# A change to a kernel

A Trainium2 kernel in raw Bass. Each change is traced through the code before it is run; then its result is given, and at the end why.

## The inputs

From the reference program:

~~~python
kernel_name = 'mk_metaformer_d4_conv_nchw512_r4_8f98a1'
~~~

The reference program's inputs, by name, type and shape:

~~~text
x: float32 [2, 128, 48, 48]
L0_conv_gn_w: float32 [128]
L0_conv_gn_b: float32 [128]
L0_conv_qkv_w: float32 [384, 128, 3, 3]
L0_conv_qkv_b: float32 [384]
L0_conv_scale: float32 [8]
L0_conv_out_w: float32 [128, 128, 3, 3]
L0_conv_out_b: float32 [128]
L0_ffn_gate_w: float32 [128, 8]
L0_ffn_w1: float32 [8, 128, 512]
L0_ffn_b1: float32 [8, 512]
L0_ffn_w2: float32 [8, 512, 128]
L0_ffn_b2: float32 [8, 128]
L0_ffn_ln_g: float32 [128]
L0_ffn_ln_b: float32 [128]
L1_conv_Wq: float32 [16, 128]
L1_conv_bq: float32 [16]
L1_conv_Wk: float32 [16, 128]
L1_conv_bk: float32 [16]
L1_conv_Wv: float32 [128, 128]
L1_conv_bv: float32 [128]
L1_ffn_Wr: float32 [128, 8]
L1_ffn_br: float32 [8]
L1_ffn_W1: float32 [8, 128, 512]
L1_ffn_b1: float32 [8, 512]
L1_ffn_W2: float32 [8, 512, 128]
L1_ffn_b2: float32 [8, 128]
L2_conv_conv_w: float32 [32, 128, 1, 1]
L2_conv_conv_b: float32 [32]
L2_conv_conv_k_w: float32 [1, 2, 1, 1]
L2_conv_conv_k_b: float32 [1]
L2_conv_conv_k2_w: float32 [1, 2, 1, 1]
L2_conv_conv_k2_b: float32 [1]
L2_conv_conv_kernel_w: float32 [25, 1, 1, 1]
L2_conv_conv_kernel_b: float32 [25]
L2_conv_conv_kernel2_w: float32 [9, 1, 1, 1]
L2_conv_conv_kernel2_b: float32 [9]
L2_conv_adap_bias: float32 [32]
L2_conv_atrous_bias: float32 [32]
L2_conv_fuse_w: float32 [128, 64, 1, 1]
L2_conv_fuse_b: float32 [128]
L2_ffn_weight: float32 [128, 128]
L2_ffn_bias: float32 [128]
L3_conv_dw_w: float32 [128, 1, 3, 3]
L3_conv_dw_b: float32 [128]
L3_conv_bn1_g: float32 [128]
L3_conv_bn1_b: float32 [128]
L3_conv_bn1_m: float32 [128]
L3_conv_bn1_v: float32 [128]
L3_conv_pw_w: float32 [128, 128, 1, 1]
L3_conv_pw_b: float32 [128]
L3_conv_bn2_g: float32 [128]
L3_conv_bn2_b: float32 [128]
L3_conv_bn2_m: float32 [128]
L3_conv_bn2_v: float32 [128]
L3_ffn_router_w: float32 [128, 8]
L3_ffn_w1: float32 [8, 128, 256]
L3_ffn_w2: float32 [8, 256, 128]
L3_ffn_w3: float32 [8, 128, 256]
~~~

## The kernel

This version passes the check below. Parts that the changes do not touch are left out, as marked.

~~~python
import math
import concourse.bass as bass
from concourse import mybir
from concourse.alu_op_type import AluOpType as ALU
from contextlib import ExitStack
F32 = mybir.dt.float32
F32R = mybir.dt.float32r
BF16 = mybir.dt.bfloat16
I32 = mybir.dt.int32
ACT = mybir.ActivationFunctionType
AX = mybir.AxisListType
ds = bass.ds
B, C, H, W = 2, 128, 48, 48
ROWS = B * H
TR = 8
T = TR * W
NT = ROWS // TR
TB = H // TR
NTOK = ROWS * W
NC = NTOK // 128
CH = T // 128
# ... lines 22 to 24 left out
E = 8
QY, QX = 3, 8
WY, WX = QY + 6, QX + 6
# ... lines 28 to 36 left out
PARTS = {1: 2, 2: 3}
JUDGED = C + E
TILES = {top: (top * (NTOK // PARTS[top]) + E * 127) // 128 for top in (1, 2)}
SLOTS = {top: -(-TILES[top] // GROUP) * GROUP for top in (1, 2)}
# ... lines 41 to 58 left out
PARAMS = Params([
    ("identity", 128), ("ones", 128), ("group_mean", 128),
    ("earlier", 128), ("tile_number", SLOTS[2]), ("order", E), ("lower", E * E),
# ... lines 62 to 73 left out
class Stage:
    def __init__(self, nc, name):
        self.nc, self.name, self.sems, self.ctx = nc, name, [], ExitStack()
    def sb(self, name, shape, dt=F32):
        return self.ctx.enter_context(self.nc.sbuf_tensor(f"{self.name}_{name}", shape, dt))
    def ps(self, name, shape=(128, 512), dt=F32):
        return self.ctx.enter_context(self.nc.psum_tensor(f"{self.name}_{name}", list(shape), dt))
    def sem(self, name):
        s = self.nc.alloc_semaphore(f"{self.name}_{name}")
        self.sems.append(s)
        return s
    def __enter__(self):
        return self
    def __exit__(self, *error):
        if error[0] is None:
            self.nc.clear_and_free_semaphores(self.sems)
            self.nc.all_engine_barrier()
            self.ctx.close()
def rows48(ap):
    return ap.rearrange("p (r w) -> p r w", w=W)
def chunk(tensor, n):
    return tensor[:, :, :].rearrange("p r w -> p (r w)")[:, n * 128:(n + 1) * 128]
def along(ap, n):
# ... lines 97 to 103 stand in the diff
        stats = s.sb("stats", [128, NC, 6])
        total, apart, squared, var, shifted, inv_var = (s.sb(n, [128, NC]) for n in ("total", "apart", "squared", "var", "shifted", "inv_var"))
        scale, shift = s.sb("scale", [128, NC]), s.sb("shift", [128, NC])
        normed = [s.sb(f"normed{u}", [128, CH, C]) for u in range(HELD)]
        turned = [s.ps(f"turned{u}") for u in range(2)]
        back = [s.ps(f"back{u}") for u in range(HELD)]
        rows_turned, copied, measured, step, root_in, root_out, scale_ready = map(
            s.sem, ("rows_turned", "copied", "measured", "step", "root_in", "root_out", "scale_ready"))
        normed_by_dve, normed_by_act, turned_back, stored = map(s.sem, ("normed_by_dve", "normed_by_act", "turned_back", "stored"))
        by_dve, by_act = range(CH - 1), range(CH - 1, CH)
# ... lines 114 to 124 stand in the diff
                        last = pe.transpose(turned[t % 2][:, j * 128:(j + 1) * 128], chunk(X, t * CH + j), P("identity"))
                    last.then_inc(rows_turned, 1)
                for t in range(NT):
                    pe.wait_ge(normed_by_dve, t + 1)
                    pe.wait_ge(normed_by_act, t + 1)
                    if t >= HELD:
                        pe.wait_ge(stored, t - HELD + 1)
                    for j in range(CH):
                        last = pe.transpose(back[t % HELD][:, j * 128:(j + 1) * 128], normed[t % HELD][:, j, :], P("identity"))
                    last.then_inc(turned_back, 1)
            @block.scalar
            def _(act):
# ... lines 137 to 144 left out
                for t in range(NT + LAG):
                    if t < NT:
# ... lines 147 to 152 left out
                    k = t - LAG
                    if k >= 0:
                        act.wait_ge(turned_back, k + 1)
                        act.activation(out_tile(k), rows48(back[k % HELD][:, 0:T]), ACT.Copy).then_inc(stored, 1)
# ... lines 157 to 162 stand in the diff
                        last = dve.bn_stats(stats[:, n, :], rows[:, n, :])
                last.then_inc(measured, 1)
                dve.wait_ge(measured, 1)
                link(dve.tensor_tensor(total[:, :], stats[:, :, 1], stats[:, :, 4], ALU.add))
# ... lines 167 to 170 left out
                link(dve.tensor_scalar(shifted[:, :], squared[:, :], 1 / C, eps, ALU.mult, ALU.add))
# ... lines 172 to 189 left out
def group_norm(nc, P, XN, high, low, full, weights, weights_high, weights_low, weights_loaded, tables, tables_rounded, tables_loaded, clears, cleared):
    with Stage(nc, "gn") as s:
# ... lines 192 to 198 left out
        step, moments_ready, grouped_ready, inv_ready, rstd_ready, affine_ready, weights_split, second_ready = map(
            s.sem, ("step", "moments_ready", "grouped_ready", "inv_ready", "rstd_ready", "affine_ready", "weights_split", "second_ready"))
        side_rounded = s.sem("side_rounded")
        def inside(image, b):
            return image[:, b * PW + 1:b * PW + 1 + H, 1:1 + W]
        with nc.Block() as block:
            @block.sync
            def _(sp):
                for target, source in clears:
                    sp.dma_start(target, source).then_inc(cleared, 16)
            @block.gpsimd
            def _(pool):
                clear_padding(pool, high)
                clear_padding(pool, low)
                pool.wait_ge(tables_loaded, 32)
                for rounded in tables_rounded:
                    last = pool.memset(rounded[:, :, :].bitcast(F32), 0.0)
                last.then_inc(side_rounded, 1)
                pool.wait_ge(side_rounded, 1)
                for rounded, given in zip(tables_rounded, tables):
                    last = pool.tensor_copy(rounded[0:1 + QY + QX, :, :], given[:, :, :])
                last.then_inc(side_rounded, 1)
                pool.wait_ge(side_rounded, 2)
                pool.tensor_scalar(tables_rounded[1][0:1, :, :], P("scale", rows=1).rearrange("p (h a) -> p h a", a=1)
                                   .broadcast_to([1, NH, NQ]), -1.0, None, ALU.mult)
                pool.wait_ge(weights_split, 1)
                pool.tensor_tensor(weights_low, weights, weights_high, ALU.subtract)
            @block.vector
            def _(dve):
# ... lines 228 to 252 left out
                dve.tensor_tensor(inside(low, 1), full[:, H:2 * H, :], inside(high, 1), ALU.subtract)
            @block.tensor
            def _(pe):
                pe.wait_ge(moments_ready, 1)
                pe.matmul(grouped[:, 0:2 * B], P("group_mean"), moments[:, :, :].rearrange("p b s -> p (b s)"),
                          start=True, stop=True).then_inc(grouped_ready, 1)
            @block.scalar
            def _(act):
                act.wait_ge(weights_loaded, 32)
                act.activation(weights_high, weights, ACT.Copy).then_inc(weights_split, 1)
                act.wait_ge(inv_ready, 1)
                act.activation(rstd[:, :], inv[:, :], ACT.Sqrt).then_inc(rstd_ready, 1)
# ... lines 265 to 271 stand in the diff
    HELD = 3
    QS = 3
    with Stage(nc, "l0") as s:
        strip = [s.sb(f"strip{k}", [128, QY, W]) for k in range(2)]
        with ExitStack() as early:
            def of_early(n, shape, dt=F32):
                return early.enter_context(nc.sbuf_tensor(f"l0_{n}", shape, dt, side="right"))
# ... lines 279 to 282 left out
            parts = [of_early(f"parts{k}", [128, 2, QY * W], F32R) for k in range(2)]
# ... lines 284 to 294 left out
        scores = [s.ps(f"scores{u}") for u in range(2)]
# ... lines 296 to 298 left out
        conv_ready, conv_used, skipped, step = map(s.sem, ("conv_ready", "conv_used", "skipped", "step"))
        squared, summed, inv_ready, factor_ready, scaled = (
            [s.sem(f"{n}{m}") for m in range(2)] for n in ("squared", "summed", "inv_ready", "factor_ready", "scaled"))
        prepared, weights_rounded, weights_split = map(s.sem, ("prepared", "weights_rounded", "weights_split"))
        zeroed = [s.sem(f"zeroed{k}") for k in range(QS)]
        queries_loaded = [s.sem(f"queries_loaded{k}") for k in range(QS)]
        parts_rounded, parts_split, keys_rounded, keys_split, values_staged = map(
            s.sem, ("parts_rounded", "parts_split", "keys_rounded", "keys_split", "values_staged"))
        scored, exped, v_turned, v_ready, mixed_ready, sums_inverted, own_ready, normed_ready, o_turned, o_stored, strip_rounded, strip_split = map(
            s.sem, ("scored", "exped", "v_turned", "v_ready", "mixed_ready", "sums_inverted", "own_ready", "normed_ready",
                    "o_turned", "o_stored", "strip_rounded", "strip_split"))
        out_ready, out_used, out_step = map(s.sem, ("out_ready", "out_used", "out_step"))
        images = (Q, K, V)
        END = 12 * 6.2 + 2.0
        def x_ready(engine, n):
            engine.wait_ge(out_used, n + 1)
        OC, STEPS = 6.2, 3
# ... lines 316 to 318 left out
        def send_paced(engine, move):
            if move == 0:
                engine.wait_ge(out_step, STEPS * 7)
        following, loads = follow(Lead(judge_at, 2, (OC * 7 - 0.2, OC * 11 - 0.2), 2, END, 0, OC * 7 + 1.0, 1.3), x_ready, send_paced)
# ... lines 323 to 333 left out
        def windows(image, n):
            at = n % UPS * 2
            first, second = (min(max(bx * QX - 3, 0), W - WX) for bx in (at, at + 1))
# ... lines 337 to 348 left out
        with nc.Block() as block:
            @block.sync
            def _(sp):
                for k in range(STRIPS):
                    if k < QS:
                        sp.wait_ge(zeroed[k], 1)
                    else:
                        sp.wait_ge(scored, (k - QS + 1) * UPS)
                    sp.wait_ge(parts_split, k + 1)
                    for h in range(NH):
                        part = slice(h * DH, (h + 1) * DH)
                        sp.dma_start(queries[k % QS][part, h, :, :].bitcast(F32), parts[k % 2][part, :, :].bitcast(F32)).then_inc(queries_loaded[k % QS], 16)
                sp.wait_ge(o_turned, UNITS)
                for target, source, arrived in loads:
                    sp.dma_start(target, source).then_inc(arrived, 16)
                following.engines.sync.run(END)
            @block.gpsimd
            def _(pool):
# ... lines 367 to 389 left out
                for m in range(2):
                    pool.wait_ge(scaled[m], NT)
# ... lines 392 to 395 left out
                for n in range(HELD, UNITS):
                    stage(n)
                    k = n // UPS
                    if n % UPS == 0 and k <= 9:
                        pool.wait_ge(weights_rounded, 1)
                        pool.tensor_tensor(wout_low[:, k - 1, :], wout[:, k - 1, :], wout_high[:, k - 1, :], ALU.subtract).then_inc(weights_split, 1)
# ... lines 402 to 409 left out
            def _(pe):
# ... lines 411 to 418 left out
                def sum_heads(m, t):
# ... lines 420 to 422 left out
                    pe.matmul(lengths[m][:, 0:T], P("same_head"), squares[m][:, :, :].rearrange("p r w -> p (r w)"), start=True, stop=True).then_inc(summed[m], 1)
# ... lines 424 to 439 left out
                def turn_values(n):
# ... lines 441 to 444 left out
                    elif n == 1:
                        pe.wait_ge(inv_ready[1], NT)
# ... lines 447 to 449 left out
                def weigh(n):
# ... lines 451 to 455 left out
                    else:
                        pe.wait_ge(conv_used, NT * 3)
# ... lines 458 to 462 left out
                def turn(n):
# ... lines 464 to 467 left out
                    for g in range(2):
                        target = turned_o[u][:, 0:2 * HG * NQ].rearrange("c (r g x) -> c r g x", g=2, x=QX)[:, :, g, :]
                        last = pe.transpose(target, normed[u][:, g, :], P("identity", rows=HG * NQ, width=HG * NQ))
                    last.then_inc(o_turned, 1)
                def convolve_out(t):
                    b, i = t // TB, t % TB
                    pe.wait_ge(strip_split, b * SPI + min(i * TR + TR, H - 1) // QY + 1)
                    if t >= 2:
                        pe.wait_ge(out_used, t - 1)
                    for k, (tap, w, x) in enumerate(out_of):
                        row = b * PW + i * TR + tap // 3
                        last = pe.matmul(rows48(scores[t % 2][:, 0:T]), w[:, tap, :], x[:, row:row + TR, tap % 3:tap % 3 + W],
                                         start=k == 0, stop=k == len(out_of) - 1)
                        if k % (len(out_of) // STEPS) == 0:
# ... lines 482 to 487 stand in the diff
                        convolve(t, c, 0, HALF)
                        if c > 0:
                            sum_heads(c - 1, t)
# ... lines 491 to 507 left out
            def _(act):
                act.preload_act_table(ACT.Sqrt)
                def evacuate(t, c):
                    act.wait_ge(conv_ready, t * 3 + c + 1)
                    act.activation(images[c][:, rows_of(t), :], rows48(conv[c][:, 0:T]), ACT.Identity, bias=P("qkv_b", first=c, width=1)).then_inc(conv_used, 1)
# ... lines 513 to 515 left out
                def round_queries(k):
# ... lines 517 to 519 left out
                    act.activation(parts[k % 2][:, 0, :], strip_of(Q, k), ACT.Copy).then_inc(parts_rounded, 1)
                def round_strip(k):
                    act.wait_ge(o_stored, (k + 1) * UPS)
                    act.activation(padded_rows(high, k), strip[k % 2][:, :, :], ACT.Copy).then_inc(strip_rounded, 1)
# ... lines 524 to 535 left out
                for n in range(UNITS):
# ... lines 537 to 540 left out
                    act.activation(probs[u][:, :, :, :].rearrange("k g p q -> k (g p q)"), scores[u][0:KEYS, 0:2 * NH * NQ], ACT.Exp).then_inc(exped, 1)
# ... lines 542 to 544 left out
                    if n == 0:
                        act.activation(wout_high, wout[:, :, :], ACT.Copy).then_inc(weights_rounded, 1)
# ... lines 547 to 554 left out
            def _(dve):
                link = Chain(dve, step)
                def square(m, t):
                    dve.wait_ge(conv_used, t * 3 + m + 1)
                    dve.tensor_tensor(squares[m][:, :, :], images[m][:, rows_of(t), :], images[m][:, rows_of(t), :], ALU.mult).then_inc(squared[m], 1)
                def invert(m, t):
                    dve.wait_ge(summed[m], t + 1)
                    link(dve.tensor_scalar(factor[m][:, :, :], rows48(lengths[m][:, 0:T]), 1e-6, None, ALU.add))
                    dve.reciprocal(factor[m][:, :, :], factor[m][:, :, :]).then_inc(inv_ready[m], 1)
                def scale(m, t):
                    dve.wait_ge(factor_ready[m], t + 1)
                    dve.tensor_tensor(images[m][:, rows_of(t), :], images[m][:, rows_of(t), :], squares[m][:, :, :], ALU.mult).then_inc(scaled[m], 1)
                def round_keys(n):
# ... lines 568 to 570 left out
                    dve.tensor_copy(held(keys[n % HELD][:, 0, :, :]), windows(K, n)).then_inc(keys_rounded, 1)
# ... lines 572 to 585 left out
                def gather(n):
                    u, k = n % 2, n // UPS
                    dve.wait_ge(o_turned, n + 1)
                    if n % UPS == 0 and k >= 2:
                        dve.wait_ge(strip_split, k - 1)
# ... lines 591 to 597 stand in the diff
                    scale(0, t)
                    if t == NT - 3:
                        dve.memset(queries[0][:, :, :, :].bitcast(F32), 0.0).then_inc(zeroed[0], 1)
                    if t == NT - 2:
# ... lines 602 to 612 left out
                def additions():
                    for t in range(NT):
                        yield OC * t + OC - 0.2
                        dve.wait_ge(out_ready, t + 1)
                        dve.scalar_tensor_tensor(X[:, rows_of(t), :], rows48(scores[t % 2][:, 0:T]), P("out_b"), X[:, rows_of(t), :], ALU.add, ALU.add).then_inc(out_used, 1)
                following.engines.vector.alongside(additions(), END)
class Programs:
    def __init__(self, *programs):
        self.due = []
        for number, program in enumerate(programs):
            self.advance(number, program)
    def advance(self, number, program):
        time = next(program, None)
        if time is not None:
            self.due.append((time, number, program))
    def run(self, until=math.inf):
        while self.due:
            entry = min(self.due, key=lambda entry: entry[0:2])
            if entry[0] >= until:
                return
            self.due.remove(entry)
            self.advance(*entry[1:])
    def alongside(self, program, until):
        for time in program:
            self.run(min(time, until))
        self.run(until)
# ... lines 639 to 642 left out
class Lead:
    def __init__(self, judge_at, parts, rank_at, banks, end, sends_from, send_at, send_gap):
        self.judge_at, self.parts, self.rank_at, self.banks, self.end = judge_at, parts, rank_at, banks, end
        self.sends_from, self.send_at, self.send_gap = sends_from, send_at, send_gap
class Mixture:
    def __init__(self, allocate, banks, engines, finish, rows_copied, slots_ready):
# ... lines 649 to 655 stand in the diff
    TP = NP // CH
    tiles = TILES[top]
    groups = SLOTS[top] // G
    HID = 256 if gated_unit else 512
    HC = HID // 128
    OWN = w_in.shape[1] // E
    SENT = 1.3 * NP * top
    COST = 1.45 if gated_unit else 1.95
    led = lead.parts if lead else 0
    turned_banks = lead.banks if lead else 2
    from_end = lead.end + 1.0 if lead else 0.0
# ... lines 667 to 675 left out
    PACED = 2 * (parts - 1) * MOVES
    first_move = lead.sends_from if lead else 0
    def begun(move):
        half = PACED // 2
# ... lines 680 to 683 left out
    def fetched_at(b, i):
        if b == parts - 1:
            return expert_at[b] + tiles * COST + 6.0 + i * SENT / TP
        return max(expert_at[b + 1] + 6.0, expert_at[0] + begun((parts - 1 + b) * MOVES + i * MOVES // TP) * COST) + 2.0
    s = Stage(nc, name)
    both = range(parts)
# ... lines 690 to 693 left out
    logits, below_peak, left, near, place, pick, peak, best, behind, summed, weight, counted = ({} for _ in range(12))
    tiles_of, starts, ends, lower, slot, slot_at, past, passed, code, codes = ({} for _ in range(10))
    x_in, xg, own, gated, h, y, turned, x_turned, pre, out = ([] for _ in range(10))
    def allocate(b, sb):
# ... lines 698 to 711 left out
        lower[b] = sb(f"{name}_lower{b}", [128, E, E])
        past[b] = sb(f"{name}_past{b}", [1, groups * G, E])
# ... lines 714 to 718 left out
    rows_turned, rows_copied, x_turned_ready, xg_ready, own_ready, pre_ready, gate_ready, h_ready, out_ready, y_ready, back_turned, added = map(
        s.sem, ("rows_turned", "rows_copied", "x_turned_ready", "xg_ready", "own_ready", "pre_ready", "gate_ready", "h_ready",
                "out_ready", "y_ready", "back_turned", "added"))
    measured, root_in, root_out, scale_ready, tokens_ready, kept_ready, picked, ranked, slots_ready, codes_ready, exp_in, exp_out, landed, mixing, step = (
# ... lines 723 to 728 stand in the diff
    def per_token(ap):
        return along(ap, E)
    def every(ap, n):
# ... lines 732 to 734 left out
    def placed(b):
        return (out[1] if apart_placed(b) else turned[0])[:, 0:(NP + 1) * E]
# ... lines 737 to 740 left out
    def expert_of(engine, b):
        held = {}
        def load(m):
            g = m // G
            if g not in held:
                held.clear()
                held[g] = engine.value_load(codes[b][0:1, ds(g, 1)], min_val=0, max_val=E ** (2 * G) - 1)
        def expert(m):
            first = next(iter(held))
            return (held[first] >> (3 * (m - first * G))) & (E - 1)
        return load, expert
    def tensor_program(pe):
        def part(b):
# ... lines 754 to 766 left out
            pe.wait_ge(rows_copied, (b + 1) * TP)
# ... lines 768 to 775 left out
            load, expert = expert_of(pe, b)
            for r in range(-2, tiles + 2):
                yield expert_at[b] + r * COST
                n = b * tiles + r
                if 0 <= r + 2 < tiles:
# ... lines 781 to 785 left out
                    pe.transpose(x_turned[n % 2][:, 0:128], x_in[g % XIN][:, a, :], P("identity")).then_inc(x_turned_ready, 1)
# ... lines 787 to 809 left out
            for i in range(TP):
                yield fetched_at(b, i + 1) + (4 if b == parts - 1 else 8)
                n = b * TP + i
                if i == 0:
                    pe.wait_ge(slots_ready[parts - 1], top)
                if n >= 2:
                    pe.wait_ge(added, n - 1)
# ... lines 817 to 892 left out
    def vector_program(dve):
        def part(b):
# ... lines 895 to 984 left out
            load, expert = expert_of(dve, b)
            for r in range(-2, tiles + 2):
# ... lines 987 to 1005 left out
                elif 0 <= r - 2 < tiles:
                    u, a = b * groups + (r - 2) // G, (r - 2) % G
                    dve.wait_ge(out_ready, n - 2 + 1)
                    if u >= 2:
                        dve.wait_ge(stored[u % 2], u // 2 * 16)
                    dve.tensor_tensor(y[u % 2][:, a, :], out[n % 2][:, 0:C], b2[:, ds(expert(r - 2) * C, C)], ALU.add).then_inc(y_ready, 1)
            for i in range(TP + 1):
# ... lines 1013 to 1028 left out
                if i >= 1:
                    n = b * TP + i - 1
                    dve.wait_ge(back_turned, n + 1)
                    dve.tensor_tensor(tile(X, n), tile(X, n), rows48(turned[n % 2][:, 0:T]), ALU.add).then_inc(added, 1)
        return Programs(*[part(b) for b in both])
    def gpsimd_program(pool):
# ... lines 1035 to 1041 left out
        def fetch(b, n, k):
            if n == 0 and k == 0:
                last = (b + 1) * groups
                pool.wait_ge(landed[b], 16 * NP * top)
                for u in range(2):
                    pool.wait_ge(stored[u], (last + 1 - u) // 2 * 16)
            pool.indirect_dma_start((tokens[b] if k == 0 else others[b])[:, n, :], None, results[b],
                                    bass.IndirectOffsetOnAxis(ap=slot_at[b][k][:, n:n + 1], axis=0)).then_inc(fetched[b][n // CH], 16)
        def moves():
            yield sent_at
            pool.wait_ge(*slots_cleared)
# ... lines 1053 to 1072 left out
    def sync_program(sp):
        def fetch(b):
            for i in range(groups):
                yield expert_at[b] + max((i - 2) * G, i * 0.1 - 2) * COST
                g = b * groups + i
                if i == 0:
                    sp.wait_ge(landed[b], 16 * NP * top)
                if g >= XIN:
                    sp.wait_ge(x_turned_ready, until(g - XIN))
                sp.dma_start(x_in[g % XIN][:, :, :], of_group(slots[b], i)).then_inc(x_loaded[g % XIN], 16)
        def store(b):
            for i in range(groups):
                yield expert_at[b] + (i + 1) * G * COST + 5
# ... lines 1086 to 1097 stand in the diff
        with s:
            for b in range(led, parts):
                allocate(b, lambda n, shape, dt=F32: s.ctx.enter_context(nc.sbuf_tensor(n, shape, dt)))
            x_in[:] = [s.sb(f"x_in{u}", [128, G, C]) for u in range(XIN)]
            xg[:] = [s.sb(f"xg{u}", [128, 128]) for u in range(RING)]
            own[:] = [s.sb(f"own{u}", [128, OWN]) for u in range(RING)]
            if gated_unit:
# ... lines 1105 to 1107 left out
            turned[:], out[:], x_turned[:], pre[:] = ([s.ps(f"{n}{u}") for u in range(2)] for n in ("turned", "out", "x_turned", "pre"))
            with nc.Block() as block:
                @block.tensor
                def _(pe):
                    engines.tensor.run()
                @block.scalar
                def _(act):
                    engines.scalar.run()
                @block.vector
                def _(dve):
                    engines.vector.run()
                @block.gpsimd
                def _(pool):
                    engines.gpsimd.run()
# ... lines 1122 to 1127 stand in the diff
    KC = KEYS // 128
    GROUPS = KEYS // T
    GS = B * GROUPS
    PIECES = 5
# ... lines 1132 to 1135 left out
    SCORES = 2
    RING = 6
    with Stage(nc, "at") as s:
        q, k = (s.sb(n, [STK, NTOK], F32R) for n in ("q", "k"))
        v = s.sb("v", [128, NC, VC])
        with ExitStack() as first:
            high = [first.enter_context(nc.sbuf_tensor(f"at_high{m}", [128, T], F32R)) for m in range(2)]
        probs = [s.sb(f"probs{r}", [128, T]) for r in range(RING)]
        projected, copied, proj_used, valued, values_used = map(s.sem, ("projected", "copied", "proj_used", "valued", "values_used"))
# ... lines 1145 to 1152 left out
        scores = [s.ps(f"scores{u}") for u in range(SCORES)]
# ... lines 1154 to 1156 left out
        q_staged, sampled_ready, sampled_used, peaks_ready, peaks_turned, peaks_staged, scored, exped, mixed_ready, normed_ready, mix_turned, added, step = map(
            s.sem, ("q_staged", "sampled_ready", "sampled_used", "peaks_ready", "peaks_turned", "peaks_staged", "scored", "exped",
                    "mixed_ready", "normed_ready", "mix_turned", "added", "step"))
        peak_step, inv_ready = s.sem("peak_step"), s.sem("inv_ready")
        PERIOD, STEP = 22.5, 1.25
        END = PERIOD * GS
        TP, SENDS = GROUPS, 9 * KC + 12
# ... lines 1164 to 1179 left out
        def x_ready(engine, n):
            g = GROUPS + n // TP * 4 + n % TP // 2
            if g < GS:
                engine.wait_ge(added, g - 1 + 1 + 2)
        def bank_taken(engine, g):
# ... lines 1185 to 1188 left out
            elif g > GROUPS + 3:
                engine.wait_ge(following.rows_copied, TP + 2 * (g - GROUPS - 4) + 2)
        def send_paced(engine, move):
# ... lines 1192 to 1194 left out
        with nc.Block() as block:
            @block.gpsimd
            def _(pool):
                pool.wait_ge(proj_used, 1)
                pool.tensor_copy(staged[0][:, :], q[:, 0:T]).then_inc(q_staged, 1)
                pool.wait_ge(proj_used, 2 * NT)
                def stage(g, u, b, after):
                    yield planned(g, -0.5)
                    if after is not None:
                        pool.wait_ge(scored, g * KC + SCORES)
                        pool.tensor_copy(staged[1 - u][:, :], q[:, ds((g + 1) * T, T)]).then_inc(q_staged, 1)
                following.engines.gpsimd.alongside(groups(pool, stage), END)
# ... lines 1207 to 1279 left out
            def _(act):
                act.preload_act_table(ACT.Exp)
                act.sem_inc(exped, SCORES)
                for t in range(NT):
                    for m, (out, bias) in enumerate(((q, "bq"), (k, "bk"))):
                        act.wait_ge(projected, 2 * t + m + 1)
                        if t:
                            act.wait_ge(proj_used, 2 * t - 1 + m)
                        act.activation(high[m][0:STK, :], proj[m][0:STK, 0:T], ACT.Identity, bias=P(bias, rows=STK))
                        act.activation(out[:, t * T:(t + 1) * T], proj[m][0:STK, 0:T], ACT.Identity, bias=P(bias, rows=STK)).then_inc(copied, 1)
                def body(g, u, b, after):
                    for n in range(KC):
                        yield planned(g, n)
                        act.wait_ge(scored, g * KC + n + 1 + SCORES)
                        act.wait_ge(mixed_ready, g * KC + n + 1)
                        act.activation(probs[n % RING][:, :], scores[n % SCORES][:, 0:T], ACT.Exp).then_inc(exped, 1)
                following.engines.scalar.alongside(groups(act, body), END)
# ... lines 1297 to 1366 left out
def dynamic_conv(nc, P, XN, X, padded):
    TAPS = 10
    CM = 32
    with Stage(nc, "dc") as s:
# ... lines 1371 to 1374 left out
        sums, mean, g = (s.sb(n, [128, B]) for n in ("sums", "mean", "g"))
# ... lines 1376 to 1388 left out
        def copy_of_f(t, j):
            b, i = t // TB, t % TB
            row = b * PF + i * TR + 2
            first = 1 if j == 3 else 0
# ... lines 1393 to 1395 left out
        with nc.Block() as block:
            @block.gpsimd
            def _(pool):
                for row, rows in ((0, 2), (PF - 2, 4), (2 * PF - 2, 2)):
                    pool.memset(F[:, row:row + rows, :], 0.0).then_inc(zeroed, 1)
                for b in range(B):
                    for first, last in ((0, 2), (W - 1, PF)):
                        pool.memset(F[:, b * PF + 2:(b + 1) * PF - 2, first:last], 0.0).then_inc(zeroed, 1)
                clear_padding(pool, padded.XP)
# ... lines 1405 to 1437 left out
            def _(act):
                def take(t):
                    act.wait_ge(pre_ready, t + 1)
                    for j in range(2):
                        target, first = copy_of_f(t, j)
# ... lines 1443 to 1474 left out
            def _(dve):
                link = Chain(dve, step)
                def take(t):
                    dve.wait_ge(pre_ready, t + 1)
                    for j in range(2, 4):
                        target, first = copy_of_f(t, j)
# ... lines 1481 to 1537 left out
                    dve.tensor_scalar(padded.diagonal[:, tap, :], P("identity"), P("dw_w", first=tap, width=1), None, ALU.mult)
# ... lines 1539 to 1546 left out
def quantised(nc, P, U, X):
    with Stage(nc, "qf") as s:
        sums, totals = s.sb("sums", [128, 2]), s.sb("totals", [128, 2])
# ... lines 1550 to 1558 left out
            def _(pe):
                pe.wait_ge(sums_ready, 1)
                pe.matmul(sums_ps[:, 0:2], P("ones"), sums[:, :], start=True, stop=True).then_inc(totals_ready, 1)
                pe.wait_ge(weight_ready, 1)
                with pe.Fori(0, NT // 2) as i:
                    for u in range(2):
                        t = i * 2 + u
                        pe.wait_ge(y_ready, t + 1)
                        pe.matmul(rows48(product[u][:, 0:T]), weight[:, :], tile(U, t), start=True, stop=True).then_inc(product_ready, 1)
            @block.scalar
            def _(act):
                act.preload_act_table(ACT.Sign)
                act.sem_inc(y_ready, FREE)
                act.wait_ge(shifted_ready, 1)
                act.activation(sign[:, :], shifted[:, :], ACT.Sign).then_inc(sign_ready, 1)
                with act.Fori(0, NT // 2) as i:
                    for u in range(2):
                        t = i * 2 + u
                        act.wait_ge(product_ready, t + 1)
                        act.wait_ge(y_used, t + 1)
                        act.activation(y[u][:, :, :], rows48(product[u][:, 0:T]), ACT.Identity, bias=P("b2f")).then_inc(y_ready, 1)
# ... lines 1580 to 1615 left out
def pruned(nc, P, X, padded):
    XP, diagonal, gain, shift = padded.XP, padded.diagonal, padded.gain, padded.shift
    HALVES = 2
    HR = H // HALVES
    with Stage(nc, "pr") as s:
# ... lines 1621 to 1630 left out
        with nc.Block() as block:
            @block.tensor
            def _(pe):
                def convolve(i):
                    if i >= 2:
                        pe.wait_ge(conv_used, i - 1)
                    for tap in range(9):
                        row = PW + i * TR + tap // 3
                        last = pe.matmul(rows48(conv[i % 2][:, 0:T]), diagonal[:, tap, :], XP[:, row:row + TR, tap % 3:tap % 3 + W], start=tap == 0, stop=tap == 8)
                    last.then_inc(conv_ready, 1)
                def mix(b):
                    pe.wait_ge(weight_ready, b + 1)
                    for t in range(b * TB, (b + 1) * TB):
                        if t >= 2:
                            pe.wait_ge(mixed_used, t - 1)
                        pe.matmul(rows48(mixed[t % 2][:, 0:T]), weight[:, b, :], tile(H1, t), start=True, stop=True).then_inc(mixed_ready, 1)
                for i in range(FIRST):
                    convolve(i)
                mix(0)
                for i in range(FIRST, TB):
                    convolve(i)
                mix(1)
            @block.scalar
            def _(act):
                def spread(i):
                    act.wait_ge(conv_ready, i + 1)
                    act.activation(tile(H1, TB + i), rows48(conv[i % 2][:, 0:T]), ACT.Relu, bias=shift[:, 0:1], scale=gain[:, 0:1]).then_inc(conv_used, 1)
# ... lines 1658 to 1661 left out
                def finish(b):
                    for t in range(b * TB, (b + 1) * TB):
                        act.wait_ge(mixed_ready, t + 1)
                        act.activation(tile(H1, t), rows48(mixed[t % 2][:, 0:T]), ACT.Relu, bias=shift[:, 1:2], scale=gain[:, 1:2]).then_inc(mixed_used, 1)
# ... lines 1666 to 1676 left out
            def _(dve):
# ... lines 1678 to 1680 left out
                def gather(k):
                    first, last = k * HR, (k + 1) * HR
# ... lines 1683 to 1697 left out
                def finish(b):
                    for t in range(b * TB, (b + 1) * TB):
                        dve.wait_ge(mixed_used, t + 1)
                        last = take_peak(1, t)
                    link(last)
                    choose(1, b, 0.001)
                    dve.scalar_tensor_tensor(image(X, b), image(H1, b), keep[:, 1, b:b + 1], image(X, b), ALU.mult, ALU.add)
# ... lines 1705 to 1721 left out
                finish(1)
def build(nc, x, params, masks, query_side, wqkv_in, wout_in, w1_0, w2_0, b2_0, w1_1, w2_1, b2_1, w13_3, w2_3, out):
    IN, OUT, BESIDE = E * (512 + 4), E * 512, E * C
    slots, results = ([nc.dram_tensor(f"{n}{b}", (SLOTS[2] * 128, C), F32, kind="Internal").ap() for b in range(max(PARTS.values()))] for n in ("slots", "results"))
    with ExitStack() as ctx:
        sb = lambda name, shape, dt=F32: ctx.enter_context(nc.sbuf_tensor(name, shape, dt))
        X = sb("X", [128, ROWS, W])
        U = sb("U", [128, ROWS, W])
        params_sb = sb("params_sb", [128, PARAMS.width])
        judge = {layer: sb(f"judge_{layer}", [128, JUDGED]) for layer in (0, 1, 3)}
# ... lines 1732 to 1780 stand in the diff
                ("high", [128, B * PW, PW]), ("low", [128, B * PW, PW]), ("wqkv_high", [128, 9, 3 * C]), ("wqkv_low", [128, 9, 3 * C])))
            with ExitStack() as given:
# ... lines 1783 to 1789 stand in the diff
                            for b in range(max(PARTS.values()))], slots_cleared)
            convolved = layer.enter_context(ExitStack())
            Q, K = (convolved.enter_context(nc.sbuf_tensor(n, [128, ROWS, W], F32, side="right")) for n in ("Q", "K"))
            in_a = out_a = beside_a = first = None
            weights_a, first_lead, loads_b = ctx.enter_context(ExitStack()), ctx.enter_context(ExitStack()), []
            def experts_1(lead, x_ready, send_paced):
                nonlocal in_a, out_a, beside_a, first
                in_a, out_a, beside_a = (weights_a.enter_context(nc.sbuf_tensor(n, [128, width], F32, side="right")) for n, width in (
                    ("in_a", IN), ("out_a", OUT), ("beside_a", BESIDE)))
                first = mixture(nc, P, "m1", X, U, 1e-5, judge[0], router_bias[:, :], 2, False, in_a[:, :], out_a, beside_a, ACT.Gelu, (loaded_0, 48),
                                loads_b, slots, cleared, results, earlier, ones, second=1e-5, lead=lead, x_ready=x_ready, send_paced=send_paced)
# ... lines 1801 to 1807 stand in the diff
            loads_b.extend([(in_b[:, :], w1_1, loaded_1), (out_b[:, :], w2_1, loaded_1), (beside_b[:, :], b2_1, loaded_1)])
            first.finish()
            first_lead.close()
            weights_a.close()
            in_3, out_3 = (ctx.enter_context(nc.sbuf_tensor(n, [128, width], F32, side="right")) for n, width in (("in_3", OUT), ("out_3", OUT // 2)))
            layer_norm(nc, P, "ln2", X, 1e-6, lambda t: tile(U, t))
            third = None
            def experts_3(lead, x_ready, send_paced):
                nonlocal third
                third = mixture(nc, P, "m3", X, U, 1e-5, judge[1], P("br"), 1, False, in_b[:, :], out_b, beside_b, ACT.Gelu, (loaded_1, 48),
                                [(in_3[:, :], w13_3, loaded_3), (out_3[:, :], w2_3, loaded_3)],
                                slots, cleared, results, earlier, ones, lead=lead, x_ready=x_ready, send_paced=send_paced)
# ... lines 1820 to 1822 left out
            attention(nc, P, U, X, experts_3)
            third.finish()
        layer_norm(nc, P, "ln4", X, 1e-6, lambda t: tile(U, t))
# ... lines 1826 to 1828 left out
        dynamic_conv(nc, P, U, X, padded)
        layer_norm(nc, P, "ln5", X, 1e-5, lambda t: tile(U, t))
        quantised(nc, P, U, X)
        layer_norm(nc, P, "ln6", X, 1e-6, lambda t: padded.XP[:, t // TB * PW + 1 + t % TB * TR:t // TB * PW + 1 + t % TB * TR + TR, 1:1 + W])
# ... lines 1833 to 1846 stand in the diff
    groups = lambda n: np.kron(np.eye(128 // n, dtype=f), np.ones((n, n), f))
    tap5, tap3 = np.zeros((4, 32, 10), f), np.zeros((4, 32, 10), f)
    tap5[:, :, 0:5] = 1
# ... lines 1850 to 1918 left out
        for v, first in enumerate((0, block, length - block)):
# ... lines 1920 to 1936 left out
def _inputs(given):
# ... lines 1938 to 1950 left out
    masks, query_side = _window_masks()
# ... lines 1952 to 1969 left out
~~~

## The check

Each version is built for the chip and then run in the instruction-level simulator with its race detector on. The run must end, and the outputs must be finite and agree with the reference within bounds. A version can fail by a data race, a semaphore race, a deadlock, NaN or inf, wrong values, a read of memory that it has not written, or a refusal by the build. The simulator fills memory that was never written with NaN and refuses most reads of bytes that still belong to an earlier tile.

## Change 1, to the kernel above

~~~diff
--- before.py
+++ after.py
@@ -97,7 +97,7 @@
     return ap.rearrange("p (a b) -> p a b", b=1).broadcast_to([ap.shape[0], ap.shape[1], n])
 def tile(tensor, t):
     return tensor[:, ds(t * TR, TR), :]
-def layer_norm(nc, P, name, X, eps, out_tile, loads=()):
+def layer_norm(nc, P, name, X, eps, out_tile, loads=(), first_loads=None, x_ready=None, all_loaded=None, zeros=None):
     HELD = 4
     with Stage(nc, name) as s:
         rows = s.sb("rows", [128, NC, C])
@@ -114,11 +114,17 @@
         with nc.Block() as block:
             @block.sync
             def _(sp):
+                if first_loads:
+                    first_loads(sp)
                 for target, source, arrived in loads:
                     sp.dma_start(target, source).then_inc(arrived, 16)
+                if all_loaded:
+                    sp.wait_ge(all_loaded, 16)
             @block.tensor
             def _(pe):
                 for t in range(NT):
+                    if x_ready:
+                        x_ready(pe, t)
                     if t >= 2:
                         pe.wait_ge(copied, t - 1)
                     for j in range(CH):
@@ -157,6 +163,8 @@
             @block.vector
             def _(dve):
                 link = Chain(dve, step)
+                if zeros is not None:
+                    dve.memset(zeros, 0.0)
                 for t in range(NT):
                     dve.wait_ge(copied, t + 1)
                     for n in range(t * CH, (t + 1) * CH):
@@ -265,7 +273,7 @@
                 act.wait_ge(affine_ready, 1)
                 act.activation(full[:, H:2 * H, :], XN[:, H:2 * H, :], ACT.Identity, bias=shift[:, 1:2], scale=gain[:, 1:2])
                 act.activation(inside(high, 1), XN[:, H:2 * H, :], ACT.Identity, bias=shift[:, 1:2], scale=gain[:, 1:2]).then_inc(second_ready, 1)
-def attention_layer(nc, P, high, low, wqkv_high, wqkv_low, wout, masks, query_side, V, Q, K, X, release, follow):
+def attention_layer(nc, P, high, low, wqkv_high, wqkv_low, wout, masks, query_side, V, Q, K, X, release, follow, judge_sums, judge_parts, judge_tables):
     STRIPS = B * SPI
     UPS = NBLK // 2
     UNITS = STRIPS * UPS
@@ -482,6 +490,8 @@
                             last.then_inc(out_step, 1)
                     last.then_inc(out_ready, 1)
                 for t in range(NT):
+                    if t == 1:
+                        judge_sums(pe, scores[0])
                     for c in range(3):
                         if t > 0:
                             pe.wait_ge(conv_used, (t - 1) * 3 + c + 1)
@@ -591,7 +601,10 @@
                     at = n % UPS * 2 * QX
                     dve.tensor_reduce(strip[k % 2][:, :, at:at + 2 * QX],
                                       turned_o[u][:, 0:2 * HG * NQ].rearrange("c (h y x) -> c y x h", h=HG, y=QY), AX.X, ALU.add).then_inc(o_stored, 1)
+                judge_parts(dve)
                 for t in range(NT):
+                    if t == 2:
+                        judge_tables(dve, scores[0])
                     square(0, t)
                     invert(0, t)
                     square(1, t)
@@ -649,7 +662,7 @@
         self.allocate, self.banks, self.engines, self.finish = allocate, banks, engines, finish
         self.rows_copied, self.slots_ready = rows_copied, slots_ready
 def mixture(nc, P, name, X, room, eps, judge, bias, top, renormalise, w_in, w_out, b2, act_func, weights_loaded, loads, slots, slots_cleared, results,
-            earlier, ones, second=None, gated_unit=False, lead=None, x_ready=None, send_paced=None):
+            earlier, ones, second=None, gated_unit=False, lead=None, x_ready=None, send_paced=None, output=None):
     G = GROUP
     parts = PARTS[top]
     NP = NC // parts
@@ -723,6 +736,7 @@
         [s.sem(f"{n}{b}") for b in both] for n in (
             "measured", "root_in", "root_out", "scale_ready", "tokens_ready", "kept_ready", "picked", "ranked", "slots_ready",
             "codes_ready", "exp_in", "exp_out", "landed", "mixing", "step"))
+    delivered = s.sem("delivered")
     x_loaded = [s.sem(f"x_loaded{u}") for u in range(XIN)]
     stored = [s.sem(f"stored{u}") for u in range(2)]
     fetched = [[s.sem(f"fetched{b}{i}") for i in range(TP)] for b in both]
@@ -1086,12 +1100,17 @@
                 g = b * groups + i
                 sp.wait_ge(y_ready, until(g))
                 sp.dma_start(of_group(results[b], i), y[g % 2][:, :, :]).then_inc(stored[g % 2], 16)
+        def deliver():
+            for n in range(NT if output is not None else 0):
+                yield fetched_at(n // TP, n % TP + 2) + 12.0
+                sp.wait_ge(added, n + 1)
+                sp.dma_start(output[:, n // TB, n % TB * T:(n % TB + 1) * T], tile(X, n).rearrange("p r w -> p (r w)")).then_inc(delivered, 16)
         def load():
             yield lead.end if lead else 0.0
             for n, (target, source, arrived) in enumerate(loads):
                 yield lead.end + 16.0 * n + 20.0 if lead else 0.0
                 sp.dma_start(target, source).then_inc(arrived, 16)
-        return Programs(load(), *[program(b) for b in both for program in (fetch, store)])
+        return Programs(deliver(), load(), *[program(b) for b in both for program in (fetch, store)])
     engines = Engines(tensor=tensor_program(nc.tensor), scalar=scalar_program(nc.scalar), vector=vector_program(nc.vector),
                       gpsimd=gpsimd_program(nc.gpsimd), sync=sync_program(nc.sync))
     def finish():
@@ -1122,6 +1141,8 @@
                 @block.sync
                 def _(sp):
                     engines.sync.run()
+                    if output is not None:
+                        sp.wait_ge(delivered, 16 * NT)
     return Mixture(allocate, banks, engines, finish, rows_copied, slots_ready)
 def attention(nc, P, XN, X, follow):
     KEYS = H * W
@@ -1732,49 +1753,55 @@
         router_bias = sb("router_bias", [128, E])
         zeros = sb("zeros", [128, C])
         earlier, ones = (sb(n, [128, 128], BF16) for n in ("earlier", "ones"))
-        loaded, conv_loaded, masks_loaded, loaded_0, loaded_1, loaded_3, slots_cleared = map(
-            nc.alloc_semaphore, ("loaded", "conv_loaded", "masks_loaded", "loaded_0", "loaded_1", "loaded_3", "slots_cleared"))
+        conv_loaded, masks_loaded, loaded_0, loaded_1, loaded_3, slots_cleared = map(
+            nc.alloc_semaphore, ("conv_loaded", "masks_loaded", "loaded_0", "loaded_1", "loaded_3", "slots_cleared"))
         def P(name, rows=128, first=0, width=None):
             at, w = PARAMS[name]
             return params_sb[0:rows, at + first:at + first + (width or w - first)]
         def images(tensor):
             return tensor[:, :, :].rearrange("p (b r) w -> p b (r w)", b=B)
-        with Stage(nc, "given") as s:
-            parts = s.sb("parts", [128, 4, E])
-            sums = s.ps("sums")
-            params_loaded, parts_ready, summed = map(s.sem, ("params_loaded", "parts_ready", "summed"))
-            with nc.Block() as block:
-                @block.sync
-                def _(sp):
-                    sp.dma_start(params_sb[:, :], params).then_inc(params_loaded, 16)
-                    sp.dma_start(images(X), x.rearrange("b c h w -> c b (h w)")).then_inc(loaded, 16)
-                    sp.wait_ge(loaded, 16)
-                @block.tensor
-                def _(pe):
-                    pe.wait_ge(parts_ready, 1)
-                    pe.matmul(sums[:, 0:4 * E], P("ones"), parts[:, :, :].rearrange("p k e -> p (k e)"), start=True, stop=True).then_inc(summed, 1)
-                @block.vector
-                def _(dve):
-                    dve.memset(zeros[:, :], 0.0)
-                    dve.wait_ge(params_loaded, 16)
-                    dve.tensor_copy(parts[:, 1, :], P("gate_1"))
-                    dve.tensor_copy(parts[:, 2, :], P("gate_3"))
-                    dve.tensor_scalar(parts[:, 0, :], P("gate_0"), P("ln_g"), None, ALU.mult)
-                    dve.tensor_scalar(parts[:, 3, :], P("gate_0"), P("ln_b"), None, ALU.mult).then_inc(parts_ready, 1)
-                    for layer in (0, 1, 3):
-                        dve.tensor_copy(judge[layer][:, 0:C], P("identity"))
-                    dve.tensor_copy(earlier[:, :], P("earlier"))
-                    dve.tensor_copy(ones[:, :], P("ones"))
-                    dve.wait_ge(parts_ready, 1)
-                    dve.wait_ge(summed, 1)
-                    dve.tensor_copy(router_bias[:, :], sums[:, 3 * E:4 * E])
-                    for k, layer in enumerate((0, 1, 3)):
-                        dve.scalar_tensor_tensor(judge[layer][:, C:JUDGED], sums[:, k * E:(k + 1) * E], -1.0 / C, parts[:, k, :], ALU.mult, ALU.add)
+        PIECES = 4
+        piece_loaded = [nc.alloc_semaphore(f"piece_loaded{k}") for k in range(PIECES)]
+        identity_loaded, params_loaded, parts_ready, summed = map(
+            nc.alloc_semaphore, ("identity_loaded", "params_loaded", "parts_ready", "summed"))
+        IDENTITY = PARAMS["identity"][1]
+        def load_inputs(sp):
+            sp.dma_start(params_sb[:, 0:IDENTITY], params[:, 0:IDENTITY]).then_inc(identity_loaded, 16)
+            half = H // 2
+            for k in range(PIECES):
+                b, first = k // 2, k % 2 * half
+                sp.dma_start(X[:, b * H + first:b * H + first + half, :].rearrange("p r w -> p (r w)"),
+                             x[b, :, first:first + half, :].rearrange("c h w -> c (h w)")).then_inc(piece_loaded[k], 16)
+            sp.dma_start(params_sb[:, IDENTITY:], params[:, IDENTITY:]).then_inc(params_loaded, 16)
+        def piece_ready(pe, t):
+            if t == 0:
+                pe.wait_ge(identity_loaded, 16)
+            if t % (TB // 2) == 0:
+                pe.wait_ge(piece_loaded[t // (TB // 2)], 16)
+        def judge_sums(pe, bank):
+            pe.wait_ge(parts_ready, 1)
+            pe.matmul(bank[:, 0:4 * E], P("ones"), parts[:, :, :].rearrange("p k e -> p (k e)"), start=True, stop=True).then_inc(summed, 1)
+        def judge_parts(dve):
+            dve.tensor_copy(parts[:, 1, :], P("gate_1"))
+            dve.tensor_copy(parts[:, 2, :], P("gate_3"))
+            dve.tensor_scalar(parts[:, 0, :], P("gate_0"), P("ln_g"), None, ALU.mult)
+            dve.tensor_scalar(parts[:, 3, :], P("gate_0"), P("ln_b"), None, ALU.mult).then_inc(parts_ready, 1)
+        def judge_tables(dve, bank):
+            for layer in (0, 1, 3):
+                dve.tensor_copy(judge[layer][:, 0:C], P("identity"))
+            dve.tensor_copy(earlier[:, :], P("earlier"))
+            dve.tensor_copy(ones[:, :], P("ones"))
+            dve.wait_ge(parts_ready, 1)
+            dve.wait_ge(summed, 1)
+            dve.tensor_copy(router_bias[:, :], bank[:, 3 * E:4 * E])
+            for k, layer in enumerate((0, 1, 3)):
+                dve.scalar_tensor_tensor(judge[layer][:, C:JUDGED], bank[:, k * E:(k + 1) * E], -1.0 / C, parts[:, k, :], ALU.mult, ALU.add)
         cleared = (slots_cleared, 16 * max(PARTS.values()))
         with ExitStack() as layer:
             lsb = lambda name, shape, dt=F32, side="left": layer.enter_context(nc.sbuf_tensor(name, shape, dt, side=side))
             flat = lambda w: w[:, :, :].rearrange("p a b -> p (a b)")
             wout = lsb("wout", [128, 9, C])
+            parts = lsb("parts", [128, 4, E])
             masks_sb = lsb("masks_sb", [128, 9, KEYS], F32R)
             query_side_sb = lsb("query_side_sb", [128, NH, NQ], F32R)
             high, low, wqkv_high, wqkv_low = (lsb(name, shape, F32R) for name, shape in (
@@ -1783,7 +1810,8 @@
                 wqkv, masks_in, side_in, full = (given.enter_context(nc.sbuf_tensor(name, shape, F32, side="right")) for name, shape in (
                     ("wqkv", [128, 27 * C]), ("masks_in", [1 + QY + QX, 9, KEYS]), ("side_in", [1 + QY + QX, NH, NQ]), ("full", [128, ROWS, W])))
                 layer_norm(nc, P, "ln0", X, 1e-6, lambda t: tile(U, t), loads=[(wqkv[:, :], wqkv_in, conv_loaded), (flat(wout), wout_in, conv_loaded),
-                                                            (masks_in[:, :, :], masks, masks_loaded), (side_in[:, :, :], query_side, masks_loaded)])
+                                                            (masks_in[:, :, :], masks, masks_loaded), (side_in[:, :, :], query_side, masks_loaded)],
+                           first_loads=load_inputs, x_ready=piece_ready, all_loaded=params_loaded, zeros=zeros[:, :])
                 group_norm(nc, P, U, high, low, full, wqkv[:, :], flat(wqkv_high), flat(wqkv_low), conv_loaded,
                            (masks_in, side_in), (masks_sb, query_side_sb), masks_loaded,
                            [(slots[b].rearrange("(a p) c -> p a c", p=128), zeros[:, :].rearrange("p (a c) -> p a c", a=1).broadcast_to([128, SLOTS[2], C]))
@@ -1801,7 +1829,8 @@
                 for b in range(lead.parts):
                     first.allocate(b, lambda n, shape, dt=F32: first_lead.enter_context(nc.sbuf_tensor(n, shape, dt, side="right")))
                 return first, [(in_a[:, :], w1_0, loaded_0), (out_a[:, :], w2_0, loaded_0), (beside_a[:, :], b2_0, loaded_0)]
-            attention_layer(nc, P, high, low, wqkv_high, wqkv_low, wout, masks_sb, query_side_sb, U, Q, K, X, convolved.close, experts_1)
+            attention_layer(nc, P, high, low, wqkv_high, wqkv_low, wout, masks_sb, query_side_sb, U, Q, K, X, convolved.close, experts_1,
+                            judge_sums, judge_parts, judge_tables)
         with ExitStack() as until_3:
             in_b, out_b, beside_b = (until_3.enter_context(nc.sbuf_tensor(n, [128, width], F32)) for n, width in (
                 ("in_b", IN), ("out_b", OUT), ("beside_b", BESIDE)))
@@ -1833,14 +1862,7 @@
         pruned(nc, P, X, padded)
         tail.close()
         mixture(nc, P, "m7", X, U, 1e-5, judge[3], None, 2, True, in_3[:, :], out_3, None, ACT.Silu, (loaded_3, 32), [],
-                slots, cleared, results, earlier, ones, gated_unit=True).finish()
-        with Stage(nc, "store") as s:
-            stored = s.sem("stored")
-            with nc.Block() as block:
-                @block.sync
-                def _(sp):
-                    sp.dma_start(out.rearrange("b c h w -> c b (h w)"), images(X)).then_inc(stored, 16)
-                    sp.wait_ge(stored, 16)
+                slots, cleared, results, earlier, ones, gated_unit=True, output=out.rearrange("b c h w -> c b (h w)")).finish()
 def _pack(given):
     import numpy as np
     f = np.float32
~~~

### Trace

1. The hunks in order.
- `layer_norm` gains four arguments. SP may run `first_loads`, then waits `all_loaded`. PE calls `x_ready(pe, t)`. DVE may memset `zeros`.
- `attention_layer` gains `judge_sums` (PE at t == 1, bank `scores[0]`), `judge_parts` (DVE before its loop) and `judge_tables` (DVE at t == 2, same bank).
- `mixture` gains `output`, semaphore `delivered`, an SP program `deliver()` and a last wait of 16 * NT.
- `build` drops stage "given" and `loaded`. It adds `piece_loaded0..3`, `identity_loaded` and a longer-lived `parts` of 128 bytes per partition, and moves `params_loaded`, `parts_ready` and `summed` outside a stage.
- `ln0` and `attention_layer` receive the hooks. Stage "store" goes, and m7 gets `output`.

2. Input pieces. H = 48, half = 24. Piece 0 fills X rows 0..23, piece 1 rows 24..47, piece 2 rows 48..71, piece 3 rows 72..95, from `x[b, :, first:first + half, :]`. Both sides are [128, 1152]. TB // 2 = 3, so PE waits piece 0 at t = 0, piece 1 at t = 3 (row 24), piece 2 at t = 6 (row 48) and piece 3 at t = 9 (row 72). Tile 11 reads rows 88..95, in piece 3. Each semaphore takes one DMA, and the wait is the full 16, as the Trainium skill's DMA page requires. Coverage is exact.

3. Does another engine read X or parameters in ln0 too early? The printed DVE code reads `rows` after `copied`, and ACT's printed code reads `back`. X is read by PE through `chunk(X, ...)`. PE takes `P("identity")` after `identity_loaded`. "identity" is the first of PARAMS, so columns 0:128 hold it and `IDENTITY` is its width, 128; the other DMA writes 128 onward, so the two do not overlap. The left-out lines of ACT and DVE are not visible, but the printed signature passes nothing that needs gain or bias. The rest of the parameters is covered by `sp.wait_ge(all_loaded, 16)` before the stage barrier, ahead of group_norm's first reads.

4. `zeros`: the memset precedes all of DVE's ln0 work. Its reader is `sp.dma_start(target, source)` in group_norm, past `all_engine_barrier()` at ln0's exit. The writes of judge, earlier and ones leave the first stage, so their readers need a look in step 6.

5. Can the judge hooks deadlock? DVE runs `judge_parts` before `square(0, 0)`, needing nothing but parameters, and increments `parts_ready` to 1. PE finishes t = 0 with convolve c = 0, 1, 2 and sum_heads(0, 0), then at t = 1 waits `parts_ready` 1, already due. DVE at t = 0 and 1 waits `conv_used` and `summed[m]`; ACT and PE supply these around PE's t = 1 matmul with no need of the tables. At t = 2 DVE waits the outer `summed` 1, given by PE at t = 1. The names do not collide: `summed` in `build` is closed over by the hooks, while attention_layer's `summed` is its own list. Likewise `parts` in `build` is bound by `lsb("parts", ...)` before any hook runs. No cycle.

6. Hazards of the values. The four writes of `parts` end with an increment on the last; the Trainium skill calls VectorE strict FIFO, and `dve.wait_ge(parts_ready, 1)` stands before DVE's reads, so its warning on same-engine read-after-write is met. The matmul writes columns 0..31 of one bank with start=True, K = 128, fp32. `scalar_tensor_tensor` takes one PSUM tensor and one SBUF tensor, which is allowed.

7. Bank `scores[0]`: is it busy during the qkv convolution, or overwritten before DVE has read it? The printed users are attention units, from `scores[u][0:KEYS...]`, `convolve_out` and `additions`. Convolution uses `conv[c]` and `lengths[m]`; their allocation is left out. The waits `inv_ready[1], NT` in turn_values and `conv_used, NT * 3` in weigh suggest that those share banks with the later value and mixing buffers rather than with the scores. A score of unit 0 needs keys from `round_keys` and queries from the `zeroed`/parts chain. `zeroed[0]` is incremented by DVE at t = NT - 3 = 9, after the bank reads at t = 2; SP then loads queries only after it. So the next PE write to the bank follows DVE's reads, if PE waits for the loaded queries, whose line is left out.

8. `deliver()` data. m7: top = 2, parts = 3, NP = 12, TP = 4, NT = 12. n = 0 waits `added` 1 and sends rows 0..7 to output[:, 0, 0:384]; n = 5 sends rows 40..47 to columns 1920:2304; n = 6 goes to batch 1, column 0; n = 11 ends at 2304. Source and target are both [128, 384]. `added` is raised by the very `tensor_tensor(tile(X, n), ...)` in order of n on DVE, so wait n + 1 covers tile n. Later adds touch other rows. `engines.sync.run()` is followed by wait 192 = 12 * 16, a full total, before the clear.

9. Can `deliver()` block SP so that its own `added` never comes? Tile 0's add needs results[0] stored. Those stores are planned up to expert_at[0] + groups * G * COST + 5. Deliver 0 is planned at fetched_at(0, 2) + 12, at least expert_at[1] + 20. The PE transpose for i = 0 is planned at fetched_at(0, 1) + 8, and DVE's add sits one iteration later, its yield left out. PE and DVE expert steps ahead of it need x_in groups that SP issues two groups early, and stores also planned ahead of it. For the last part, fetched_at(2, i) starts at expert_at[2] + tiles * COST + 6 and steps 7.8; deliver of n = 8 is planned at +33.6, past every store. Every SP instruction an add needs has an earlier planned time, so SP has already issued it.

10. With output None, `range(0)` yields nothing and `advance` gets None from `next`, so nothing is queued. For i = 5, `fetched_at` calls `begun` at 4.25 MOVES for b = 1, above PACED = 4 MOVES. Its body is partly left out; the printed uses are times only, and a late time merely delays a send.

11. Space and removed waits. Growth is 128 bytes per partition while `layer` lives; the total cannot be formed. The `loaded` wait is replaced by the piece waits; the store's wait by `delivered`. The new semaphores outside stages are never reused, so no clear is needed.

12. Weighing: no fault follows from the printed lines. The riskiest access is DVE's read of `scores[0]` at t = 2 against unit 0's score matmul, closed by `zeroed[0]` at t = NT - 3 behind it on DVE and the query loads that wait for it. Next is SP's order in m7, closed by the planned times in step 9. The remaining risk lies in left-out bank aliases and SBUF space. A pass is forecast.

Verdict before the run: it passes the check (chance of passing: 82 in 100).

### Result

The version passed the check. It also gave the right result on a Trainium2 chip.

## Why change 1 passed

A near version deadlocked:

~~~text
DeadlockException: Deadlock detected!
simulate(): machine quiescent with 5 timeline(s) still parked — deadlock:
  Core 0: PE waits for SP, SP waits for DVE, DVE waits for ACT, ACT waits for PE.
  The program has branches, so an instruction said to be still to come may never run.
  Core 0: PE is stuck at I-29149 (EventSemaphore, just before kernel.py:800): m7_x_loaded1 (Sem118) is 80 and must be >= 96. SP I-33826 (DMACopy, kernel.py:1096) would add 16, but comes 2 instructions after I-33823, where SP is stuck; 2 more instructions would add to it.
[cut]
~~~

From that version to this one:

~~~diff
--- before.py
+++ after.py
@@ -1103,5 +1103,5 @@
         def deliver():
             for n in range(NT if output is not None else 0):
-                yield fetched_at(n // TP, n % TP + 1) + 5.0
+                yield fetched_at(n // TP, n % TP + 2) + 12.0
                 sp.wait_ge(added, n + 1)
                 sp.dma_start(output[:, n // TB, n % TB * T:(n % TB + 1) * T], tile(X, n).rearrange("p r w -> p (r w)")).then_inc(delivered, 16)
~~~

The weakest place is `deliver()` in m7. SP is one in-order stream, and `sp.wait_ge(added, n + 1)` holds back the next part's `x_in` loads and stores. The deciding rule comes from the code: `Programs` issues by planned time, so a blocking wait must be planned after every SP instruction that its own `added` needs.

For parts 0 and 1, PE plans the transpose of tile i at `fetched_at(b, i + 1) + 8`, and DVE adds one trip later. PE reaches it only after next-part expert tiles planned earlier, which need SP's loads. The near version placed the wait at `fetched_at(n // TP, n % TP + 1) + 5.0`, 3 before that transpose. This version uses `n % TP + 2` and `+ 12.0`, at least 4 after it, plus one fetch step.

The message fits: PE lacks `m7_x_loaded1` (80, needs 96), and the `DMACopy` that would add 16 comes after I-33823, where SP is stuck waiting for DVE. DVE waits for ACT, and ACT for PE. I-33823 is likely the wait on `added`; the message does not name its semaphore.

For the judge hooks, DVE reads the bank at t = 2, before it raises `zeroed[0]` at t = NT - 3 = 9.

The trace in hindsight. The forecast was right. Step 9 decided it: it asked whether `deliver()` could block SP ahead of the loads and stores its own `added` needs, and compared planned times, which is what the near version got wrong. Its numbers recount: 20, 7.8 and 33.6. Step 5 leaves out `sum_heads(1, 0)` at c = 2, which changes nothing.

Step 9 rests on left-out lines for DVE's yield, `expert_at` and `GROUP`; step 7 on the wait for loaded queries and on bank aliases; step 10 on the body of `begun`; step 11 on the space total. The pass settles these for the simulator, and the chip run gave the right result.

To carry over. When a blocking wait is added to an in-order queue whose programs are merged by planned time, compare its planned time with that of the work it waits for, and check that every load and store this work needs is issued before the wait.
